# Splitting the SwiGLU step on the Vector engine into two separately scheduled events, for the routed and shared tiles and for the dense last batch

A Trainium2 kernel in raw Bass, reviewed for correctness before it was run.

## The reference

~~~python
import numpy as np
import jax
import jax.numpy as jnp
def _softmax(x, axis=-1):
    return jax.nn.softmax(x, axis=axis)
def _gelu(x):
    return jax.nn.gelu(x, approximate=True)
def _silu(x):
    return jax.nn.silu(x)
def _sigmoid(x):
    return jax.nn.sigmoid(x)
def _layernorm(x, axis=-1, eps=1e-05):
    m = jnp.mean(x, axis=axis, keepdims=True)
    v = jnp.var(x, axis=axis, keepdims=True)
    return (x - m) / jnp.sqrt(v + eps)
def _scatter_add(tgt, idx, src, axis=0):
    return tgt.at[idx].add(src)
def _segment_sum(src, seg, n):
    return jax.ops.segment_sum(src, seg, n)
kernel_name = 'mk_seq_postln_d1_jaxref_r8_7b682f'
def setup_inputs(seed: int=0):
    np.random.seed(seed)
    _w = jnp.asarray
    def _L0_attn_setup():
        import jax, jax.numpy as jnp
        import numpy as np
        D_MODEL = 128
        NUM_HEADS = 16
        D_K = D_MODEL // NUM_HEADS
        ROPE_THETA = 10000.0
        def _apply_rope(t):
            S, dk = (t.shape[-2], t.shape[-1])
            inv_freq = 1.0 / ROPE_THETA ** (jnp.arange(0, dk, 2) / dk)
            angles = jnp.outer(jnp.arange(S), inv_freq)
            cos = jnp.repeat(jnp.cos(angles), 2, axis=-1).astype(t.dtype)
            sin = jnp.repeat(jnp.sin(angles), 2, axis=-1).astype(t.dtype)
            t_even = t[..., 0::2]
            t_odd = t[..., 1::2]
            t_rot = jnp.stack([-t_odd, t_even], axis=-1).reshape(t.shape)
            return t * cos + t_rot * sin
        key = jax.random.key(seed)
        kx, kq, kk, kv, ko = jax.random.split(key, 5)
        B, S = (4, 256)
        std = (2.0 / (D_MODEL + D_MODEL)) ** 0.5
        def w(k):
            return jax.random.truncated_normal(k, -3.0, 3.0, (D_MODEL, D_MODEL), jnp.float32) * std
        return {'x': jax.random.normal(kx, (B, S, D_MODEL), jnp.float32), 'Wq': w(kq), 'Wk': w(kk), 'Wv': w(kv), 'Wo': w(ko)}
    _L0_attn_in = _L0_attn_setup()
    def _L0_ffn_setup():
        import jax, jax.numpy as jnp
        import numpy as np
        D, H, E, K, S = (128, 256, 8, 2, 1)
        B, L = (4, 256)
        key = jax.random.key(seed)
        ks = jax.random.split(key, 9)
        std = 0.02
        return {'x': jax.random.normal(ks[0], (B, L, D), dtype=jnp.float32), 'router_w': jax.random.normal(ks[1], (E, D), dtype=jnp.float32) * std, 'experts_bias': jnp.zeros((E,), dtype=jnp.float32), 'w1': jax.random.normal(ks[2], (E, D, H), dtype=jnp.float32) * std, 'w3': jax.random.normal(ks[3], (E, D, H), dtype=jnp.float32) * std, 'w2': jax.random.normal(ks[4], (E, H, D), dtype=jnp.float32) * std, 'sw1': jax.random.normal(ks[5], (S, D, H), dtype=jnp.float32) * std, 'sw3': jax.random.normal(ks[6], (S, D, H), dtype=jnp.float32) * std, 'sw2': jax.random.normal(ks[7], (S, H, D), dtype=jnp.float32) * std}
    _L0_ffn_in = _L0_ffn_setup()
    _d = {'L0_attn_x': _L0_attn_in['x'], 'L0_attn_Wq': _L0_attn_in['Wq'], 'L0_attn_Wk': _L0_attn_in['Wk'], 'L0_attn_Wv': _L0_attn_in['Wv'], 'L0_attn_Wo': _L0_attn_in['Wo'], 'L0_ffn_router_w': _L0_ffn_in['router_w'], 'L0_ffn_experts_bias': _L0_ffn_in['experts_bias'], 'L0_ffn_w1': _L0_ffn_in['w1'], 'L0_ffn_w3': _L0_ffn_in['w3'], 'L0_ffn_w2': _L0_ffn_in['w2'], 'L0_ffn_sw1': _L0_ffn_in['sw1'], 'L0_ffn_sw3': _L0_ffn_in['sw3'], 'L0_ffn_sw2': _L0_ffn_in['sw2']}
    _x0 = _d['L0_attn_x']
    _d['L0_attn_x'] = jax.random.normal(jax.random.fold_in(jax.random.key(seed), 1), (8, 512, 128), dtype=_x0.dtype)
    del _x0
    return _d
def reference(L0_attn_x, L0_attn_Wq, L0_attn_Wk, L0_attn_Wv, L0_attn_Wo, L0_ffn_router_w, L0_ffn_experts_bias, L0_ffn_w1, L0_ffn_w3, L0_ffn_w2, L0_ffn_sw1, L0_ffn_sw3, L0_ffn_sw2):
    def _L0_attn_ref(x, Wq, Wk, Wv, Wo):
        import jax, jax.numpy as jnp
        import numpy as np
        D_MODEL = 128
        NUM_HEADS = 16
        D_K = D_MODEL // NUM_HEADS
        ROPE_THETA = 10000.0
        def _apply_rope(t):
            S, dk = (t.shape[-2], t.shape[-1])
            inv_freq = 1.0 / ROPE_THETA ** (jnp.arange(0, dk, 2) / dk)
            angles = jnp.outer(jnp.arange(S), inv_freq)
            cos = jnp.repeat(jnp.cos(angles), 2, axis=-1).astype(t.dtype)
            sin = jnp.repeat(jnp.sin(angles), 2, axis=-1).astype(t.dtype)
            t_even = t[..., 0::2]
            t_odd = t[..., 1::2]
            t_rot = jnp.stack([-t_odd, t_even], axis=-1).reshape(t.shape)
            return t * cos + t_rot * sin
        B, S, D = x.shape
        H, dk = (NUM_HEADS, D_K)
        q = jnp.einsum('bsi,io->bso', x, Wq).reshape(B, S, H, dk).swapaxes(1, 2)
        k = jnp.einsum('bsi,io->bso', x, Wk).reshape(B, S, H, dk).swapaxes(1, 2)
        v = jnp.einsum('bsi,io->bso', x, Wv).reshape(B, S, H, dk).swapaxes(1, 2)
        q = _apply_rope(q)
        k = _apply_rope(k)
        scores = jnp.einsum('bhqd,bhkd->bhqk', q, k) / dk ** 0.5
        causal = jnp.tril(jnp.ones((S, S), dtype=bool))
        scores = jnp.where(causal, scores, -jnp.inf)
        attn = jax.nn.softmax(scores, axis=-1)
        out = jnp.einsum('bhqk,bhkd->bhqd', attn, v)
        out = out.swapaxes(1, 2).reshape(B, S, D)
        return jnp.einsum('bsi,io->bso', out, Wo)
    def _L0_ffn_ref(x, router_w, experts_bias, w1, w3, w2, sw1, sw3, sw2):
        import jax, jax.numpy as jnp
        import numpy as np
        D, H, E, K, S = (128, 256, 8, 2, 1)
        B, L = (4, 256)
        b, l, d = x.shape
        xf = x.reshape(-1, d)
        sg = jnp.einsum('td,sdh->tsh', xf, sw1)
        su = jnp.einsum('td,sdh->tsh', xf, sw3)
        shared_out = jnp.einsum('tsh,shd->td', jax.nn.silu(sg) * su, sw2)
        logits = xf @ router_w.T + experts_bias
        rw, sel = jax.lax.top_k(logits, K)
        rw = jax.nn.softmax(rw.astype(jnp.float32), axis=-1).astype(x.dtype)
        cw = (jax.nn.one_hot(sel, E, dtype=x.dtype) * rw[..., None]).sum(axis=1)
        g = jnp.einsum('td,edh->teh', xf, w1)
        u = jnp.einsum('td,edh->teh', xf, w3)
        eo = jax.nn.silu(g) * u
        moe_out = jnp.einsum('te,teh,ehd->td', cw, eo, w2)
        return (moe_out + shared_out).reshape(b, l, d)
    x = L0_attn_x
    x = _layernorm(x + _L0_attn_ref(x, L0_attn_Wq, L0_attn_Wk, L0_attn_Wv, L0_attn_Wo), axis=-1)
    x = _layernorm(x + _L0_ffn_ref(x, L0_ffn_router_w, L0_ffn_experts_bias, L0_ffn_w1, L0_ffn_w3, L0_ffn_w2, L0_ffn_sw1, L0_ffn_sw3, L0_ffn_sw2), axis=-1)
    return x
_drawn_inputs = setup_inputs
def setup_inputs(seed=0):
    import zlib
    import numpy as np
    out = dict(_drawn_inputs(seed))
    spreads = {'L0_ffn_experts_bias': (0.0, 0.8)}
    factors = {'L0_ffn_router_w': 8.0,
     'L0_ffn_w1': 8.0,
     'L0_ffn_w3': 8.0,
     'L0_ffn_w2': 8.0,
     'L0_ffn_sw1': 6.965,
     'L0_ffn_sw3': 6.879,
     'L0_ffn_sw2': 6.885}
    for name, (base, spread) in spreads.items():
        noise = np.random.default_rng([zlib.crc32(name.encode()), seed]).standard_normal(out[name].shape)
        drawn = base * np.exp(spread * noise) if base else spread * noise
        out[name] = jnp.asarray(drawn.astype(out[name].dtype))
    for name, factor in factors.items():
        out[name] = (out[name] * factor).astype(out[name].dtype)
    return out
~~~

## The kernel before

This version passed the check below.

Parts that the change does not touch are left out, as marked.

~~~python
from contextlib import ExitStack
import numpy as np
import concourse.bass as bass
from concourse import mybir
ALU = mybir.AluOpType
ACT = mybir.ActivationFunctionType
F32 = mybir.dt.float32
BF16 = mybir.dt.bfloat16
I32 = mybir.dt.int32
U32 = mybir.dt.uint32
AX_X = mybir.AxisListType.X
P = 128
NEG = -3.0e38
EPS = 1e-5
TWO_ONES = float(np.array([0x3F803F80], np.uint32).view(np.float32)[0])
SLOTS = [(0, 0), (0, 1), (1, 0), (1, 1), (0, 2), (2, 0), (3, 3)]
FIRST = [(6, 1), (0, 1), (2, 1), (5, 1), (1, 1), (3, 1), (0, 0), (1, 0), (4, 0), (4, 1), (2, 0), (3, 0), (5, 0)]
BY_ACT = [(0, 3), (0, 5), (0, 7), (0, 8), (0, 11), (0, 12)]
SORTED = [[0], [1, 2], [3, 4], [5, 6]]
AT = dict(weight_ahead=76.6758, tables=4.6839, fill=-92.6537, fill_step=26.5101, routed0=9.7812, routed1=-2.4771,
          routed2=94.1742, stay=0.5066, values=-6.0437, v=28.6479, rows1=-3.4282, maxima1=-70.9427, heads_T0=-13.9465,
          heads_T1=-146.4493, out_T=8.173, out=-103.0336, ln1_stats=-14.654, ln1=4.2788, x1_T=25.3213, router=35.3098,
          weights=73.6842, load_residual=141.5857, load_x=-38.9539, x_T=-67.1932, project0=-52.9724,
          project1=-59.7359, rope=22.9814, rest=116.8036, low=-83.9468, store_parts=-114.2905, stack0=-83.7348,
          stack1=-47.6884, rows0=-4.6968, maxima0=-79.5766, count=-2.5934, rank=-88.8743, scatter=128.3214,
          scatter_step=0.3553, shared=24.003, shared_step=2.5976, routed=49.6062, margin=1.4161, apart=2.141,
          T=-0.828, tanh=18.0034, glu=-7.352, down=-59.9696, stored=-39.2754, weight_late=17.0329, gather=24.049,
          gather_step=0.0, combine=48.0274, lull_from=-59.7088, lull_to=20.1841, lull=1.5999,
          routed_last_but_one=-1.7702, routed_last=8.4694, apart_last=0.0, gather_last=153.9798,
          gather_step_last=1.0755, combine_last=22.0226, dense=30.4663, dense_step=3.1375, dense_tanh=-11.569,
          dense_glu=66.1028, dense_down=60.2332, dense_mix=-44.1709, dense_weight=-101.7562,
          dense_weight_step=16.4612)
PHASES = 12
LATER = {("act", "T"): (-231.19, -197.78, -432.38, -591.81, -659.48, -656.25, -505.22, -392.93, -156.67, -102.89,
         31.91, -192.47),
         ("act", "dense_tanh"): (259.86, 5.55, 88.3, 123.29, -266.78, 26.21, -94.53, -202.83, -202.46, 138.49, 34.8,
         -229.97),
         ("act", "down"): (503.15, 706.19, 606.53, 390.33, 661.04, 699.08, 784.95, 610.94, 583.32, 497.16, 148.96,
         119.18),
         ("act", "first_act"): (-70.69, -58.42, -81.48, -18.87, -2.13, -35.69, 6.35, -32.88, -52.62, -44.48, -30.03,
# ... lines 41 to 175 left out
         217.7)}
COST = dict(
    pe=dict(x_T=(480, 660), project=(1800, 1970), v=(930, 1080), max_rows=(110, 290), values=(2300, 2390), heads_T=(890, 1060),
            out_T=(490, 630), out=(970, 1160), x1_T=(490, 660), router=(880, 1060), count=(220, 310), rank=(620, 720),
            T=(110, 290), gate=(910, 1080), down=(460, 620), dense_gate=(1720, 1880), dense_down=(1800, 1960), dense_end=(460, 620), score_pair=(235, 410), max_pair=(235, 410)),
    act=dict(x_T=(490, 620), rope=(960, 1080), rest=(960, 1080), store_last=(600, 3600), first_act=(600, 2600), v=(490, 620), values=(490, 620), out=(490, 620),
             x1_T=(490, 620), weights=(110, 220), T=(160, 300), tanh=(275, 410), dense_tanh=(490, 620), down=(173, 300), scores=(480, 620)),
    dve=dict(project=(1200, 1310), max=(690, 800), max_rows=(1085, 1180), rope=(1160, 1250), rest=(1160, 1250),
             low=(1160, 1280), heads_T=(803, 910), ln1_stats=(2120, 2260), ln1=(1030, 1140), router=(1955, 2060),
             weights=(490, 600), count=(560, 660), rank=(1480, 1590), glu=(790, 900), dense_glu=(1280, 1400), mix=(1140, 1260), mix_end=(280, 400), combine=(2340, 2340),
             ln2_stats=(1390, 1510), ln2=(1030, 1140)),
    pool=dict(rope=(2310, 2380), rest=(2090, 2160), low=(2090, 2160), scores=(365, 440), scatter=(1010, 4700),
              gather=(1010, 4700), shared_rows=(415, 480), ln1=(1030, 1090), ln2=(1030, 1090)),
    sp=dict(tables=(1800, 4500), fill=(800, 4500), load_x=(500, 2900), load_residual=(500, 3800), store_parts=(700, 3700), stack=(635, 2900), first=(480, 2500), maxima=(1800, 2950),
            load_rows=(480, 4200), weight=(1000, 4300), store_rows=(480, 3400), out_rows=(480, 3300)))
SMALL = dict(max=0.89, rope=0.55, rest=0.55, low=0.55)
QUARTER = {("dve", "ln2_stats"): 0.36, ("dve", "ln2"): 0.28, ("pool", "ln2"): 0.9, ("sp", "out_rows"): 0.9}
FIRST_ISSUES = 6000
GAP, GAP_LAST, GAP_END = 2600, 1300, 0
HOLD = 1000
SWITCH = 180
HELD = dict(score_pair=4, max_pair=4)
READ = dict(ln1_stats=650, router=450, count=300, rank=900)
PLANNED = []
def build_block(nc, x, wq, wk, wqr, wkr, wv, wo, cos, sin, ident, mask, router, bias, experts, consts, out):
    B, S, D = x.shape
    NE = experts.shape[0]
    E = NE - 1
    W = experts.shape[2]
    H = 16
    DK = D // H
    T = S // P
    SCALE = float(DK) ** -0.5
    KS = 64
    FLAT = len(SLOTS) - 1
    PER_PV = 4
    HH = H // 2
    MAX_UNITS = [[(0, 3, 0)], [(1, 3, 0)], [(0, 2, 0), (0, 0, 3 * P)], [(1, 2, 0), (1, 0, 3 * P)],
                 [(0, 1, 0), (1, 1, 2 * P)]]
    PAIR_UNITS = [[(0, 0, 0)], [(1, 0, 0)], [(0, 1, 0), (0, 3, 3 * P)], [(1, 1, 0), (1, 3, 3 * P)],
                  [(0, 2, 0), (1, 2, 2 * P)]]
    NU = len(PAIR_UNITS)
    NB = NU * (H // 2)
    BLOCKS = H // 4
    LEAD = 3
    GROUPS = H // PER_PV
    UPG = NB // GROUPS
    PRING = 16
    group_of = {s: g for g, members in enumerate(SORTED) for s in members}
    TILES = [2 * len(members) * S // P + E - 1 for members in SORTED]
    NT = max(TILES)
    MOST = max(len(members) for members in SORTED) * T
    LAST, DENSE = B - 1, len(SORTED)
    XQ = 4
    PLACES = 3
    XRING, WRING, YRING, HRING, TRING = 3, 8, 4, 3, 3
    X1RING, ACCRING = 6, 8
    FILL = 3
    FILLS = (NT + FILL - 1) // FILL
# ... lines 235 to 321 left out
    over = NB * LAST + NB
    weighed = max(at for at, _, kind, _ in events if kind == "weight") + 0.01
    for e in range(E):
        at = over + AT["dense"] + AT["dense_step"] * 2 * e
        add(max(over + AT["dense_weight"], weighed) + AT["dense_weight_step"] * e, "weight", DENSE, e)
        for c in range(2):
            now = at + AT["dense_step"] * c
            add(now, "dense_gate", e, c)
            add(now + AT["dense_tanh"], "dense_tanh", e, c)
            add(now + AT["dense_glu"], "dense_glu", e, c)
        if e < E - 1:
            add(at + AT["dense_down"], "dense_down", e)
            add(at + AT["dense_down"] + AT["dense_mix"], "mix", e)
        else:
            for t in range(T):
                add(at + AT["dense_down"] + 0.1 * t, "dense_end", t)
                add(at + AT["dense_down"] + AT["dense_mix"] + 0.1 * t, "mix_end", t)
    end = max(at + AT["dense_down"] + AT["dense_mix"], max(at for at, _, kind, _ in events if kind == "out_rows"))
    for k, kind in enumerate(("ln2_stats", "ln2", "out_rows")):
        for t in range(T):
# ... lines 342 to 344 left out
    steps, last_at = [], None
    for at, _, kind, key in sorted(events):
        if kind == "step":
            last_at = at if last_at is None else max(at, last_at + AT["apart"])
            steps.append((last_at, key))
    for i, (at, key) in enumerate(steps):
        if key[0] == "routed":
            add(at + AT["T"], "T", *key[1:])
        add(at, "gate", i)
        for kind in ("tanh", "glu", "down"):
            add(at + AT[kind], kind, i)
        add(at + AT["stored"], "shared_rows" if key[0] == "shared" else stored_by(key[1])[1], i)
    STEP = [key for _, key in steps]
    step_of = {key: i for i, key in enumerate(STEP)}
    READER = {"out_T": ("act", "out"), "out": ("dve", "ln1_stats"), "max_rows": ("dve", "max_rows"), "router": ("dve", "router"),
              "count": ("dve", "count"), "rank": ("dve", "rank"), "gate": ("dve", "glu"), "project": ("dve", "project"),
              "heads_T": ("dve", "heads_T"), "score_pair": ("act", "scores"), "max_pair": ("dve", "max"),
              "dense_gate": ("dve", "dense_glu"), "dense_down": ("dve", "mix"), "dense_end": ("dve", "mix_end")}
    order_of = {}
    for at, _, kind, key in sorted(events, key=lambda event: event[:2]):
# ... lines 365 to 368 left out
    weight_at = {key: n for n, (_, key) in enumerate(order_of["weight"])}
    shared_at = {i: n for n, i in enumerate(i for i, key in enumerate(STEP) if key[0] == "shared")}
    tiles_in = {g: [(s, t, r) for s in members for t in range(T) for r in range(2)] for g, members in enumerate(SORTED)}
    loads_in = {g: (TILES[g] + XQ - 1) // XQ for g in range(len(SORTED))}
    def uses_of(kind, key):
        engine, reader = READER.get(kind, ("act", kind))
        if kind in ("score_pair", "max_pair"):
            units = [(key[0], 2 * key[1] + pair) for pair in range(2)]
            return [((reader, *unit), (engine, reader, *unit)) for unit in units]
        if kind in ("project", "heads_T", "dense_gate"):
            return [((kind, *key, n), (engine, reader, *key)) for n in range(2)]
        return [((kind, *key), (engine, reader, *key))]
    def weight_read_by(g, k):
        if g < DENSE:
            return ("down", step_of[("routed", g, k)])
        return ("dense_down", k) if k < E - 1 else ("dense_end", T - 1)
    def split(kind, s):
        return [("dve" if s == 0 else "pool", kind, s, n) for n in split_of(s)]
    def stacked_by(s, half):
# ... lines 388 to 397 left out
    def needs(engine, kind, *key):
# ... lines 399 to 458 left out
        if engine == "act":
# ... lines 460 to 465 left out
                return first_needs(*key[1:])
            if kind == "store_last":
                _, g, k = STEP[s]
                return [("act", "down", s)] + [("pool", "gather", g - 2, *tile) for tile in tiles_in.get(g - 2, ()) if k == 0]
            if kind == "out":
                return [("pe", "out_T", s, 0)]
            if kind == "weights":
                return [("dve", "router", s, 0)]
            if kind == "tanh":
                return [("pe", "gate", s), ("dve", "glu", s - 2)]
            if kind == "dense_tanh":
                return [("pe", "dense_gate", *key), ("dve", "dense_glu", s - 1, key[1])]
            if kind == "scores":
                n = NB * s + key[1] - PRING
                return [("pe", "score_pair", s, key[1] // 2), ("pe", "values", n // NB, n % NB // UPG)]
            return [("pe", kind, *key)]
        if engine == "dve":
            if kind == "max":
                return [("pe", "max_pair", s, key[1] // 2)]
            if kind == "rope":
                return [("dve", "project", s, key[1])]
# ... lines 487 to 490 left out
            if kind == "ln1":
                found = [("pool", "ln1", s, 0)]
                if s >= X1RING:
                    g = group_of[s - X1RING]
                    found += [("pool", "scatter", g, *tile) for tile in tiles_in[g]]
                    found += [("pool", "shared_rows", step_of[("shared", s - X1RING, t)]) for t in range(T)]
                return found
            if kind == "weights":
                return [("act", "weights", s, 0)]
            if kind == "glu":
                return [("act", "tanh", s), ("pe", "down", s - HRING)]
            if kind == "combine":
                return [("pool", "gather", group_of[s], s, t, r) for t in range(T) for r in range(2)] + \
                       [("pool", "shared_rows", step_of[("shared", s, t)]) for t in range(T)] + [("dve", "weights", s, 0)]
            if kind == "dense_glu":
                return [("act", "dense_tanh", *key), ("pe", "dense_down", s - 2)]
            if kind == "mix":
                return [("pe", "dense_down", s), ("dve", "weights", LAST, 0)] + \
                       [("pool", "shared_rows", step_of[("shared", LAST, t)]) for t in range(T)]
            if kind == "mix_end":
                return [("pe", "dense_end", s), ("dve", "mix", E - 2)]
            if kind == "ln2_stats":
                return [("dve", "mix_end", key[1]) if s == LAST else ("dve", "combine", *key), ("dve", "ln2", s - 1, T)]
            if kind == "ln2":
                return [("pool", "ln2", *key), ("sp", "out_rows", s - 1, T)]
# ... lines 516 to 576 left out
    def plan():
# ... lines 578 to 606 left out
        while tries:
# ... lines 608 to 612 left out
            for kind, found in queue[engine].items():
# ... lines 614 to 617 left out
                if engine == "pe" and tiled == (kind in ("score_pair", "max_pair")):
                    rank -= AT["stay"]
                if waits[part] or due[part] > now or best is not None and first <= rank:
                    continue
                if kind in ("scatter", "gather"):
# ... lines 623 to 693 left out
    with ExitStack() as ctx:
        def sb(name, shape, dt=F32):
            return ctx.enter_context(nc.sbuf_tensor(name, shape, dt))
        def sem(name):
            return ctx.enter_context(nc.semaphore(name))
# ... lines 699 to 739 left out
        scratch = nc.dram_tensor("parts_scratch", [2, 4, P, S], BF16).ap()
        rows_in = [nc.dram_tensor(f"rows_in{n}", [NT * P, D], F32).ap() for n in range(2)]
        rows_out = [nc.dram_tensor(f"rows_out{n}", [NT * P, D], F32).ap() for n in range(2)]
        ps = ctx.enter_context(nc.psum_tensor("ps", [P, 8, S], F32))
# ... lines 744 to 778 left out
        def full(*use):
            return bank_full[bank_of[use]]
        def free(*use):
            return bank_free[bank_of[use]]
        def filled(*use):
# ... lines 784 to 787 left out
        STACK = 16 * len(SLOTS)
        FIRST_LOADS = 4
        WARM = 10
# ... lines 791 to 806 left out
        def rope_sum(eng, s, n):
            for c in (n,) if n < 2 else range(2):
                for turned in range(2):
                    eng.wait_ge(*drained("project", s, c, turned))
            c = halves(n)
            eng.tensor_tensor(qk[:, c, :], qk[:, c, :], rest[:, c, :], ALU.add).then_inc(qk_sb, 1)
# ... lines 813 to 843 left out
        def store_rows(eng, i):
            _, g, k = STEP[i]
            use = routed_use[(g, k)]
            eng.wait_ge(*drained("down", i))
            if k == 0 and g >= 2:
                for s in SORTED[g - 2]:
# ... lines 850 to 948 left out
        def _(pool):
# ... lines 950 to 972 left out
            def scatter(g, s, t, r):
# ... lines 974 to 981 left out
                pool.indirect_dma_start(
                    out=rows_in[g % 2], out_offset=bass.IndirectOffsetOnAxis(ap=slot[:, r, s, t:t + 1], axis=0),
                    in_=x1[:, s % X1RING, t, :], in_offset=None).then_inc(scattered[g % 2], 16)
            def gather(g, s, t, r):
                if s == SORTED[g][0] and t == 0 and r == 0:
                    for n in range(YRING):
# ... lines 988 to 994 left out
            def add_shared(i):
                _, s, t = STEP[i]
                pool.wait_ge(*drained("down", i))
                if t == 0 and s >= ACCRING:
                    pool.wait_ge(y_sb_done, T * (s - ACCRING + 1))
# ... lines 1000 to 1024 left out
        def _(act):
            def exp_unit(s, v):
# ... lines 1027 to 1031 left out
                act.activation(probs[:, (s * NB + v) % PRING, :], bank("scores", s, v), ACT.Exp, scale=SCALE)\
                   .then_inc(free("scores", s, v), 1)
            def copy_xT(s):
                act.wait_ge(*filled("x_T", s, 0))
                if s >= 2:
                    act.wait_ge(*filled("v", s - 2, 0))
                    for c in range(2):
                        act.wait_ge(*filled("project", s - 2, c, 1))
                act.activation(xT[:, s % 2, :], bank("x_T", s, 0), ACT.Copy).then_inc(free("x_T", s, 0), 1)
            def split_high(s, n):
                if s > 0:
# ... lines 1043 to 1053 left out
            def store_v(s):
# ... lines 1055 to 1059 left out
                act.activation(va[:, :, :, 0:DK], bank("v", s, 0).rearrange("p (t h d) -> p t h d", t=T, h=H),
                               ACT.Copy).then_inc(free("v", s, 0), 1)
            def values_out(s, g):
                act.wait_ge(*filled("values", s, g))
                if g == 0 and s > 0:
                    act.wait_ge(*filled("heads_T", s - 1, 1, 1))
                act.activation(ot[:, g, :], bank("values", s, g), ACT.Copy).then_inc(free("values", s, g), 1)
            def copy_onT(s):
                act.wait_ge(*filled("out_T", s, 0))
                act.activation(onT[:, :], bank("out_T", s, 0), ACT.Copy).then_inc(free("out_T", s, 0), 1)
            def copy_x1T(s):
                act.wait_ge(*filled("x1_T", s, 0))
                if s >= 2:
                    for t in range(T):
                        act.wait_ge(*filled("gate", step_of[("shared", s - 2, t)]))
                act.activation(x1T[:, s % 2, :], bank("x1_T", s, 0), ACT.Copy).then_inc(free("x1_T", s, 0), 1)
            def gap_exp(s):
                act.wait_ge(gap_done, s + 1)
                act.activation(egap[:, :], gap[:, :], ACT.Exp).then_inc(egap_done, 1)
            def copy_rows_T(g, k):
                use = routed_use[(g, k)]
                act.wait_ge(*filled("T", g, k))
                if use >= TRING:
                    act.wait_ge(*filled("gate", step_of[("routed", *routed_key[use - TRING])]))
                act.activation(xgT[:, use % TRING, :], bank("T", g, k)[:, 0:P], ACT.Copy).then_inc(free("T", g, k), 1)
            def half_tanh(i):
                act.wait_ge(*filled("gate", i))
                if i >= 2:
                    act.wait_ge(gate_done, i - 1)
                act.activation(th[:, i % 2, :], bank("gate", i)[:, 0:2 * P], ACT.Tanh, scale=0.5).then_inc(th_done, 1)
            def copy_rows(i):
                act.wait_ge(*filled("down", i))
                if STEP[i][0] == "shared":
                    use = shared_use[i]
                    if use >= 2:
                        act.wait_ge(acc_done, use - 1)
                    act.activation(y_shared[:, use % 2, :], bank("down", i)[:, 0:D], ACT.Copy).then_inc(free("down", i), 1)
                else:
                    use = routed_use[STEP[i][1:]]
                    if use >= YRING:
                        act.wait_ge(rows_stored[use % YRING], 16 * (use // YRING))
                    act.activation(y_routed[:, use % YRING, :], bank("down", i)[:, 0:D], ACT.Copy).then_inc(free("down", i), 1)
            def dense_tanh(e, c):
                n = 2 * e + c
                act.wait_ge(*filled("dense_gate", e, c, 1))
                if e > 0:
                    act.wait_ge(*drained("dense_gate", e - 1, c, 0))
                act.activation(dense_th[:, c, :], bank("dense_gate", e, c, 0), ACT.Tanh, scale=0.5).then_inc(dense_th_done, 1)
            act.wait_ge(setup_p, 1)
            act.activation(egap[:, :], minus_half[:, :], ACT.Exp)
# ... lines 1110 to 1141 left out
        def _(pe):
            def take(*use):
                if nth[use] > 0:
                    pe.wait_ge(free(*use), nth[use])
            def x_transposes(s):
                pe.wait_ge(x_in, s * 16 + 16)
# ... lines 1148 to 1150 left out
                last.then_inc(full("x_T", s, 0), 1)
            def project(s, c):
                pe.wait_ge(*drained("x_T", s, 0))
                for n, w in enumerate(((wq_sb, wqr_sb), (wk_sb, wkr_sb))[c]):
                    take("project", s, c, n)
                    pe.matmul(bank("project", s, c, n), w[:, :], xT[:, s % 2, :], start=True, stop=True)\
                      .then_inc(full("project", s, c, n), 1)
            def project_v(s):
                pe.wait_ge(*drained("x_T", s, 0))
# ... lines 1160 to 1208 left out
            def heads_transposes(s, pair):
                pe.wait_ge(*drained("values", s, GROUPS - 1))
                for n in range(2):
                    t = 2 * pair + n
                    take("heads_T", s, pair, n)
                    for g in range(GROUPS):
                        last = pe.transpose(bank("heads_T", s, pair, n)[:, g * P:(g + 1) * P], ot[:, g, t * P:(t + 1) * P], ident_sb[:, :])
                    last.then_inc(full("heads_T", s, pair, n), 1)
            def out_transposes(s):
                for pair in range(2):
                    for n in range(2):
                        pe.wait_ge(*drained("heads_T", s, pair, n))
                take("out_T", s, 0)
                for t in range(T):
# ... lines 1223 to 1244 left out
            def count_experts(g):
# ... lines 1246 to 1249 left out
                for n, (s, t) in enumerate(tiles):
                    last = pe.matmul(bank("count", g)[0:E, 0:1], both[:, s, t, :], column["ones"][:, 0:1],
                                     start=(n == 0), stop=(n == len(tiles) - 1))
                last.then_inc(full("count", g), 1)
            def rank(g):
                members = SORTED[g]
                n = len(members) * T
# ... lines 1257 to 1268 left out
                pe.matmul(bank("rank", g)[:, MOST * E:MOST * E + E], padded[:, :], column["upto"][0:E, :], start=False, stop=True,
                          skip_group_check=True).then_inc(full("rank", g), 1)
            def rows_transpose(g, k):
                use = rows_use[(g, k // XQ)]
# ... lines 1273 to 1275 left out
            def up_gate(i):
# ... lines 1277 to 1288 left out
                for j in range(4):
                    last = pe.matmul(bank("gate", i)[:, j * P:(j + 1) * P], w[:, j * P:(j + 1) * P], moving,
                                     start=True, stop=True)
                last.then_inc(full("gate", i), 1)
            def down(i):
                if STEP[i][0] == "shared":
                    w = w_shared[:, :]
                else:
                    w = w_tile[:, weight_use[STEP[i][1:]] % WRING, :]
                pe.wait_ge(*drained("gate", i))
                take("down", i)
                for half in range(2):
                    last = pe.matmul(bank("down", i)[:, 0:D], hid[:, i % HRING, half * P:(half + 1) * P],
                                     w[:, (4 + half) * P:(5 + half) * P], start=(half == 0), stop=(half == 1))
                last.then_inc(full("down", i), 1)
            def dense_up_gate(e, c):
                pe.wait_ge(*drained("x1_T", LAST, 0))
                use = weight_use[(DENSE, e)]
                pe.wait_ge(w_here[use % WRING], 16 * (use // WRING + 1))
                for n in range(2):
                    take("dense_gate", e, c, n)
                    pe.matmul(bank("dense_gate", e, c, n), w_tile[:, use % WRING, (2 * n + c) * P:(2 * n + c + 1) * P],
                              x1T[:, LAST % 2, :], start=True, stop=True).then_inc(full("dense_gate", e, c, n), 1)
            def dense_rows(into, e, t):
                use = weight_use[(DENSE, e)]
# ... lines 1314 to 1316 left out
                return last
            def dense_down(e):
                for c in range(2):
                    pe.wait_ge(*drained("dense_gate", e, c, 1))
                take("dense_down", e)
                for t in range(T):
                    last = dense_rows(bank("dense_down", e)[:, t * P:(t + 1) * P], e, t)
                last.then_inc(full("dense_down", e), 1)
            def dense_end(t):
                for c in range(2):
                    pe.wait_ge(*drained("dense_gate", E - 1, c, 1))
                take("dense_end", t)
                dense_rows(bank("dense_end", t)[:, 0:P], E - 1, t).then_inc(full("dense_end", t), 1)
# ... lines 1330 to 1379 left out
        def _(dve):
            def link(ins, semaphore, value):
                ins.then_inc(semaphore, 1)
                dve.wait_ge(semaphore, value)
            def rope_products(s, c):
                if s > 0:
                    dve.wait_ge(part2, split_count(s - 1, 0))
                for n, (dst, table) in enumerate(((qk, cos_sb), (rest, sin_sb))):
                    dve.wait_ge(*filled("project", s, c, n))
                    dve.tensor_tensor(dst[:, c, :], bank("project", s, c, n), table[:, :], ALU.mult)\
                       .then_inc(free("project", s, c, n), 1)
            def max_unit(s, u):
                use = max_use[(s, u)]
# ... lines 1393 to 1396 left out
                for k, i, at in MAX_UNITS[b]:
                    h, w = HH * (block // 2) + HH // 2 * pair + 2 * (block % 2) + k, i * P + P
                    ins = dve.tensor_tensor_reduce(sums[:, use % 2, at:at + w], bank("max", s, u)[:, at:at + w],
                                                   mask_sb[:, S - w:S], -1.0, 3.0e38, ALU.add, ALU.min,
                                                   negmax[:, h:h + 1, i])
                ins.then_inc(free("max", s, u), 1)
            def split_max(s, half):
                k = 2 * s + half
# ... lines 1405 to 1410 left out
                link(dve.tensor_copy(mparts[:, 1, :], mrest[:, :]), max_chain, 3 * k + 3)
                dve.tensor_tensor(mparts[:, 2, :], mrest[:, :], mparts[:, 1, :], ALU.subtract).then_inc(free("max_rows", s, half), 1)
            def normalize(s, pair):
                for n in range(2):
                    dve.wait_ge(*filled("heads_T", s, pair, n))
                    oq = bank("heads_T", s, pair, n).rearrange("p (h c) -> p h c", c=32)
                    ins = dve.reciprocal(rden[:, 2 * pair + n, :], oq[:, :, DK])
                link(ins, rden_done, 2 * s + pair + 1)
                for n in range(2):
                    t = 2 * pair + n
                    oq = bank("heads_T", s, pair, n).rearrange("p (h c) -> p h c", c=32)
                    dve.tensor_tensor(on[:, t, :].rearrange("p (h d) -> p h d", d=DK), oq[:, :, 0:DK],
                                      rden[:, t, :].rearrange("p (h o) -> p h o", o=1).broadcast_to([P, H, DK]),
                                      ALU.mult).then_inc(free("heads_T", s, pair, n), 1)
            def layernorm_stats(n, rows, src, st, m, ve, chain, var_sem):
                for t in range(rows.start, rows.stop):
# ... lines 1427 to 1432 left out
            def layernorm_end(n, rows, src, m, rs, rstd_sem, dst, dst_sem):
                dve.wait_ge(rstd_sem, n + 1)
                for t in range(rows.start, rows.stop):
                    dve.tensor_scalar(dst[:, t, :], src[:, t, :], m[:, t, 0:1], rs[:, t:t + 1],
                                      ALU.subtract, ALU.mult).then_inc(dst_sem, 1)
            def layernorm1_stats(s):
                dve.wait_ge(*filled("out", s, 0))
# ... lines 1440 to 1449 left out
            ROUTE = 6
# ... lines 1451 to 1474 left out
            def route_weights(s):
# ... lines 1476 to 1478 left out
                if s < LAST:
                    dve.tensor_tensor(rw[:, s, :, 1], rw[:, s, :, 0], egap[:, :], ALU.mult).then_inc(rw_done, 1)
                    return
                link(dve.tensor_tensor(rw[:, s, :, 1], rw[:, s, :, 0], egap[:, :], ALU.mult), rw_done, s + 1)
# ... lines 1483 to 1486 left out
            def pad_counts(g):
                n = len(SORTED[g]) * T
                dve.wait_ge(*filled("count", g))
                link(dve.tensor_tensor(above[:, 0:n], bank("count", g)[0:E, 0:1].broadcast_to([E, n]), column["thr"][0:E, 0:n], ALU.is_gt),
                     *drained("count", g))
# ... lines 1492 to 1494 left out
            def place_rows(g):
                members = SORTED[g]
                n = len(members) * T
                s0, s1 = members[0], members[-1] + 1
                dve.wait_ge(*filled("rank", g))
                ranks = bank("rank", g)[:, 0:n * E].rearrange("p (n e) -> p n e", e=E)
                for r in range(2):
# ... lines 1502 to 1506 left out
                    dve.tensor_reduce(slot_f[:, r, 0:n], place[:, r, 0:n, :], AX_X, ALU.add)
                link(dve.tensor_reduce(expert_f[:, 0:TILES[g]], reached[:, 0:TILES[g], :], AX_X, ALU.add), slot_chain, g + 1)
                for r in range(2):
                    ins = dve.tensor_copy(slot[:, r, s0:s1, :].rearrange("p s t -> p (s t)"), slot_f[:, r, 0:n])
                ins.then_inc(slot_done, 1)
                dve.tensor_scalar(expert[:, g % 2, 0:TILES[g]], expert_f[:, 0:TILES[g]], float(E - 1), None, ALU.min)\
                   .then_inc(expert_done, 1)
            def gated(i):
                dve.wait_ge(th_done, i + 1)
                both_halves = bank("gate", i)
                link(dve.scalar_tensor_tensor(out=gate[:, i % 2, :], in0=th[:, i % 2, :], scalar=1.0, in1=both_halves[:, 0:2 * P],
                                              op0=ALU.add, op1=ALU.mult), gate_done, i + 1)
                if i >= HRING:
                    dve.wait_ge(*filled("down", i - HRING))
                if STEP[i][0] == "shared":
                    dve.scalar_tensor_tensor(out=hid[:, i % HRING, :], in0=gate[:, i % 2, :], scalar=0.5, in1=both_halves[:, 2 * P:4 * P],
                                             op0=ALU.mult, op1=ALU.mult).then_inc(free("gate", i), 1)
                else:
                    dve.tensor_tensor(hid[:, i % HRING, :], gate[:, i % 2, :], both_halves[:, 2 * P:4 * P], ALU.mult)\
                       .then_inc(free("gate", i), 1)
            def dense_gated(e, c):
                n = 2 * e + c
                dve.wait_ge(dense_th_done, n + 1)
                link(dve.scalar_tensor_tensor(out=dense_gate[:, c, :], in0=dense_th[:, c, :], scalar=1.0,
                                              in1=bank("dense_gate", e, c, 0), op0=ALU.add, op1=ALU.mult),
                     *drained("dense_gate", e, c, 0))
                if e >= 2:
                    dve.wait_ge(*filled("dense_down", e - 2))
                dve.tensor_tensor(dense_hid[:, 2 * (e % 2) + c, :], dense_gate[:, c, :], bank("dense_gate", e, c, 1), ALU.mult)\
                   .then_inc(free("dense_gate", e, c, 1), 1)
            def mix(e, t, rows):
                return dve.scalar_tensor_tensor(out=acc[:, LAST % ACCRING, t, :], in0=rows, scalar=cw[:, 0, t, e:e + 1],
                                                in1=acc[:, LAST % ACCRING, t, :], op0=ALU.mult, op1=ALU.add)
            def mix_tiles(e):
                dve.wait_ge(*filled("dense_down", e))
                dve.wait_ge(acc_done, T * (LAST + 1))
                if e > 0:
                    dve.wait_ge(*drained("dense_down", e - 1))
                for t in range(T):
                    ins = mix(e, t, bank("dense_down", e)[:, t * P:(t + 1) * P])
                ins.then_inc(free("dense_down", e), 1)
            def mix_end(t):
                dve.wait_ge(*filled("dense_end", t))
                dve.wait_ge(*drained("dense_down", E - 2))
                link(mix(E - 1, t, bank("dense_end", t)[:, 0:P]), *drained("dense_end", t))
            def combine(s):
                dve.wait_ge(gathered[s % 2], 16 * 2 * T * (s // 2 + 1))
                dve.wait_ge(acc_done, T * (s + 1))
# ... lines 1555 to 1568 left out
            for kind, key in line("dve"):
# ... lines 1570 to 1590 left out
                    layernorm1_end(key[0])
                elif kind == "router":
                    route(key[0])
                elif kind == "weights":
                    route_weights(key[0])
                elif kind == "count":
                    pad_counts(*key)
                elif kind == "rank":
                    place_rows(*key)
                elif kind == "glu":
                    gated(*key)
                elif kind == "combine":
                    combine(key[0])
                elif kind == "dense_glu":
                    dense_gated(*key)
                elif kind == "mix":
                    mix_tiles(*key)
                elif kind == "mix_end":
                    mix_end(*key)
                elif kind == "ln2_stats":
                    layernorm2_stats(*key)
                elif kind == "ln2":
                    layernorm2_end(*key)
_INS = ["x", "wq", "wk", "wqr", "wkr", "wv", "wo", "cos", "sin", "ident", "mask", "router", "bias", "experts", "consts"]
def kernel(L0_attn_x, L0_attn_Wq, L0_attn_Wk, L0_attn_Wv, L0_attn_Wo, L0_ffn_router_w, L0_ffn_experts_bias,
# ... lines 1616 to 1619 left out
    B, S, D = L0_attn_x.shape
    H, E = 16, L0_ffn_w1.shape[0]
# ... lines 1622 to 1637 left out
    wide = lambda row: np.tile(np.asarray(row, np.float32), (P, 1))
# ... lines 1639 to 1654 left out
    args = [nc.dram_tensor(f"in_{k}", arrays[f"in_{k}"].shape, mybir.dt.from_np(arrays[f"in_{k}"].dtype),
                           kind="ExternalInput").ap() for k in _INS]
    out = nc.dram_tensor("out", (B, S, D), F32, kind="ExternalOutput").ap()
# ... lines 1658 to 1661 left out
~~~

## The change

Each gated-FFN step previously ran as one Vector event: the multiply by (tanh + 1), a wait for its own result, then the multiply by the up half. The change makes these two events, `gated` and `glu` (with `dense_gated` and `dense_glu` for the last batch), each with its own cost, priority and dependencies. The planner can then fill the latency between the two products with other Vector work. ScalarE may also reuse its tanh buffer, and TensorE the dense gate bank, as soon as the first product is done.

~~~diff
--- before.py
+++ after.py
@@ -23,13 +23,13 @@
           weights=73.6842, load_residual=141.5857, load_x=-38.9539, x_T=-67.1932, project0=-52.9724,
           project1=-59.7359, rope=22.9814, rest=116.8036, low=-83.9468, store_parts=-114.2905, stack0=-83.7348,
           stack1=-47.6884, rows0=-4.6968, maxima0=-79.5766, count=-2.5934, rank=-88.8743, scatter=128.3214,
           scatter_step=0.3553, shared=24.003, shared_step=2.5976, routed=49.6062, margin=1.4161, apart=2.141,
-          T=-0.828, tanh=18.0034, glu=-7.352, down=-59.9696, stored=-39.2754, weight_late=17.0329, gather=24.049,
+          T=-0.828, tanh=18.0034, gated=-7.352, glu=-7.352, down=-59.9696, stored=-39.2754, weight_late=17.0329, gather=24.049,
           gather_step=0.0, combine=48.0274, lull_from=-59.7088, lull_to=20.1841, lull=1.5999,
           routed_last_but_one=-1.7702, routed_last=8.4694, apart_last=0.0, gather_last=153.9798,
           gather_step_last=1.0755, combine_last=22.0226, dense=30.4663, dense_step=3.1375, dense_tanh=-11.569,
-          dense_glu=66.1028, dense_down=60.2332, dense_mix=-44.1709, dense_weight=-101.7562,
+          dense_gated=66.1028, dense_glu=66.1028, dense_down=60.2332, dense_mix=-44.1709, dense_weight=-101.7562,
           dense_weight_step=16.4612)
 PHASES = 12
 LATER = {("act", "T"): (-231.19, -197.78, -432.38, -591.81, -659.48, -656.25, -505.22, -392.93, -156.67, -102.89,
          31.91, -192.47),
@@ -181,9 +181,9 @@
     act=dict(x_T=(490, 620), rope=(960, 1080), rest=(960, 1080), store_last=(600, 3600), first_act=(600, 2600), v=(490, 620), values=(490, 620), out=(490, 620),
              x1_T=(490, 620), weights=(110, 220), T=(160, 300), tanh=(275, 410), dense_tanh=(490, 620), down=(173, 300), scores=(480, 620)),
     dve=dict(project=(1200, 1310), max=(690, 800), max_rows=(1085, 1180), rope=(1160, 1250), rest=(1160, 1250),
              low=(1160, 1280), heads_T=(803, 910), ln1_stats=(2120, 2260), ln1=(1030, 1140), router=(1955, 2060),
-             weights=(490, 600), count=(560, 660), rank=(1480, 1590), glu=(790, 900), dense_glu=(1280, 1400), mix=(1140, 1260), mix_end=(280, 400), combine=(2340, 2340),
+             weights=(490, 600), count=(560, 660), rank=(1480, 1590), gated=(335, 455), glu=(335, 430), dense_gated=(600, 720), dense_glu=(600, 700), mix=(1140, 1260), mix_end=(280, 400), combine=(2340, 2340),
              ln2_stats=(1390, 1510), ln2=(1030, 1140)),
     pool=dict(rope=(2310, 2380), rest=(2090, 2160), low=(2090, 2160), scores=(365, 440), scatter=(1010, 4700),
               gather=(1010, 4700), shared_rows=(415, 480), ln1=(1030, 1090), ln2=(1030, 1090)),
     sp=dict(tables=(1800, 4500), fill=(800, 4500), load_x=(500, 2900), load_residual=(500, 3800), store_parts=(700, 3700), stack=(635, 2900), first=(480, 2500), maxima=(1800, 2950),
@@ -327,8 +327,9 @@
         for c in range(2):
             now = at + AT["dense_step"] * c
             add(now, "dense_gate", e, c)
             add(now + AT["dense_tanh"], "dense_tanh", e, c)
+            add(now + AT["dense_gated"], "dense_gated", e, c)
             add(now + AT["dense_glu"], "dense_glu", e, c)
         if e < E - 1:
             add(at + AT["dense_down"], "dense_down", e)
             add(at + AT["dense_down"] + AT["dense_mix"], "mix", e)
@@ -350,9 +351,9 @@
     for i, (at, key) in enumerate(steps):
         if key[0] == "routed":
             add(at + AT["T"], "T", *key[1:])
         add(at, "gate", i)
-        for kind in ("tanh", "glu", "down"):
+        for kind in ("tanh", "gated", "glu", "down"):
             add(at + AT[kind], kind, i)
         add(at + AT["stored"], "shared_rows" if key[0] == "shared" else stored_by(key[1])[1], i)
     STEP = [key for _, key in steps]
     step_of = {key: i for i, key in enumerate(STEP)}
@@ -374,9 +375,11 @@
         engine, reader = READER.get(kind, ("act", kind))
         if kind in ("score_pair", "max_pair"):
             units = [(key[0], 2 * key[1] + pair) for pair in range(2)]
             return [((reader, *unit), (engine, reader, *unit)) for unit in units]
-        if kind in ("project", "heads_T", "dense_gate"):
+        if kind == "dense_gate":
+            return [((kind, *key, n), ("dve", ("dense_gated", "dense_glu")[n], *key)) for n in range(2)]
+        if kind in ("project", "heads_T"):
             return [((kind, *key, n), (engine, reader, *key)) for n in range(2)]
         return [((kind, *key), (engine, reader, *key))]
     def weight_read_by(g, k):
         if g < DENSE:
@@ -471,11 +474,11 @@
                 return [("pe", "out_T", s, 0)]
             if kind == "weights":
                 return [("dve", "router", s, 0)]
             if kind == "tanh":
-                return [("pe", "gate", s), ("dve", "glu", s - 2)]
+                return [("pe", "gate", s), ("dve", "gated", s - 2)]
             if kind == "dense_tanh":
-                return [("pe", "dense_gate", *key), ("dve", "dense_glu", s - 1, key[1])]
+                return [("pe", "dense_gate", *key), ("dve", "dense_gated", s - 1, key[1])]
             if kind == "scores":
                 n = NB * s + key[1] - PRING
                 return [("pe", "score_pair", s, key[1] // 2), ("pe", "values", n // NB, n % NB // UPG)]
             return [("pe", kind, *key)]
@@ -496,15 +499,19 @@
                     found += [("pool", "shared_rows", step_of[("shared", s - X1RING, t)]) for t in range(T)]
                 return found
             if kind == "weights":
                 return [("act", "weights", s, 0)]
+            if kind == "gated":
+                return [("act", "tanh", s), ("dve", "glu", s - 2)]
             if kind == "glu":
-                return [("act", "tanh", s), ("pe", "down", s - HRING)]
+                return [("dve", "gated", s), ("pe", "down", s - HRING)]
             if kind == "combine":
                 return [("pool", "gather", group_of[s], s, t, r) for t in range(T) for r in range(2)] + \
                        [("pool", "shared_rows", step_of[("shared", s, t)]) for t in range(T)] + [("dve", "weights", s, 0)]
+            if kind == "dense_gated":
+                return [("act", "dense_tanh", *key), ("dve", "dense_glu", s - 1, key[1])]
             if kind == "dense_glu":
-                return [("act", "dense_tanh", *key), ("pe", "dense_down", s - 2)]
+                return [("dve", "dense_gated", *key), ("pe", "dense_down", s - 2)]
             if kind == "mix":
                 return [("pe", "dense_down", s), ("dve", "weights", LAST, 0)] + \
                        [("pool", "shared_rows", step_of[("shared", LAST, t)]) for t in range(T)]
             if kind == "mix_end":
@@ -1512,25 +1519,27 @@
                 dve.tensor_scalar(expert[:, g % 2, 0:TILES[g]], expert_f[:, 0:TILES[g]], float(E - 1), None, ALU.min)\
                    .then_inc(expert_done, 1)
             def gated(i):
                 dve.wait_ge(th_done, i + 1)
-                both_halves = bank("gate", i)
-                link(dve.scalar_tensor_tensor(out=gate[:, i % 2, :], in0=th[:, i % 2, :], scalar=1.0, in1=both_halves[:, 0:2 * P],
-                                              op0=ALU.add, op1=ALU.mult), gate_done, i + 1)
+                dve.scalar_tensor_tensor(out=gate[:, i % 2, :], in0=th[:, i % 2, :], scalar=1.0, in1=bank("gate", i)[:, 0:2 * P],
+                                         op0=ALU.add, op1=ALU.mult).then_inc(gate_done, 1)
+            def hidden(i):
+                dve.wait_ge(gate_done, i + 1)
                 if i >= HRING:
                     dve.wait_ge(*filled("down", i - HRING))
+                up = bank("gate", i)[:, 2 * P:4 * P]
                 if STEP[i][0] == "shared":
-                    dve.scalar_tensor_tensor(out=hid[:, i % HRING, :], in0=gate[:, i % 2, :], scalar=0.5, in1=both_halves[:, 2 * P:4 * P],
+                    dve.scalar_tensor_tensor(out=hid[:, i % HRING, :], in0=gate[:, i % 2, :], scalar=0.5, in1=up,
                                              op0=ALU.mult, op1=ALU.mult).then_inc(free("gate", i), 1)
                 else:
-                    dve.tensor_tensor(hid[:, i % HRING, :], gate[:, i % 2, :], both_halves[:, 2 * P:4 * P], ALU.mult)\
-                       .then_inc(free("gate", i), 1)
+                    dve.tensor_tensor(hid[:, i % HRING, :], gate[:, i % 2, :], up, ALU.mult).then_inc(free("gate", i), 1)
             def dense_gated(e, c):
                 n = 2 * e + c
                 dve.wait_ge(dense_th_done, n + 1)
-                link(dve.scalar_tensor_tensor(out=dense_gate[:, c, :], in0=dense_th[:, c, :], scalar=1.0,
-                                              in1=bank("dense_gate", e, c, 0), op0=ALU.add, op1=ALU.mult),
-                     *drained("dense_gate", e, c, 0))
+                dve.scalar_tensor_tensor(out=dense_gate[:, c, :], in0=dense_th[:, c, :], scalar=1.0,
+                                         in1=bank("dense_gate", e, c, 0), op0=ALU.add, op1=ALU.mult).then_inc(free("dense_gate", e, c, 0), 1)
+            def dense_hidden(e, c):
+                dve.wait_ge(*drained("dense_gate", e, c, 0))
                 if e >= 2:
                     dve.wait_ge(*filled("dense_down", e - 2))
                 dve.tensor_tensor(dense_hid[:, 2 * (e % 2) + c, :], dense_gate[:, c, :], bank("dense_gate", e, c, 1), ALU.mult)\
                    .then_inc(free("dense_gate", e, c, 1), 1)
@@ -1596,14 +1605,18 @@
                 elif kind == "count":
                     pad_counts(*key)
                 elif kind == "rank":
                     place_rows(*key)
+                elif kind == "gated":
+                    gated(*key)
                 elif kind == "glu":
-                    gated(*key)
+                    hidden(*key)
                 elif kind == "combine":
                     combine(key[0])
+                elif kind == "dense_gated":
+                    dense_gated(*key)
                 elif kind == "dense_glu":
-                    dense_gated(*key)
+                    dense_hidden(*key)
                 elif kind == "mix":
                     mix_tiles(*key)
                 elif kind == "mix_end":
                     mix_end(*key)
~~~

## The check

The check is the build for the chip, then a run in the instruction-level simulator with its race detector on. The run must end, and the outputs must be finite and agree with the reference within bounds. The ways it can end:

A. it passes
B. a data race: two accesses to the same memory (SBUF, PSUM or DRAM) that nothing orders, a PSUM bank conflict among them
C. a semaphore race: a wait that different increments can meet, or an increment or clear that is not ordered with a wait and can change what the wait sees
D. deadlock or hang: instructions wait on each other for ever, whether the build finds the cycle, the simulator stops, or the run times out
E. NaN or inf turns up in an output or on the way
F. wrong values: finite, but they differ from the reference by more than the check allows
G. a read of memory that was never written or still holds another tile's data, or an access out of bounds
H. the build refuses the kernel: no space, an operand or instruction that the hardware rules do not allow, or a check of the builder such as low-precision accumulation
I. the chip stops the program with an error

## The review, before the run

**Least trusted: reuse of `gate[:, i % 2, :]` and `dense_gate[:, c, :]`.**
- `gated(i)` overwrites the slot that `hidden(i-2)` read. Its only explicit wait is `dve.wait_ge(th_done, i + 1)`.
- The old self-wait after `gated(i-1)` came later than `hidden(i-2)` in the Vector stream, so it proved that read complete. Now the wait is `dve.wait_ge(gate_done, i + 1)` inside `hidden`.
- With order gated(i), gated(i+1), hidden(i), hidden(i+1), gated(i+2), no Vector self-wait proves `hidden(i)` finished. `hidden(i+1)` waits for gated(i+1), which was issued earlier.
- `half_tanh(i+2)` waits `gate_done >= i+1`, which covers only gated(i).
- If TensorE runs `down(i)` before `up_gate(i+2)`, the order is closed: `down` waits `drained("gate", i)`. That is the usual order, but nothing visible fixes it.
- What remains is an earlier read and a later write on one in-order engine. `needs` pins their program order: `gated` returns `("dve", "glu", s - 2)`, and `dense_gated` returns `("dve", "dense_glu", s - 1, key[1])`.
- VectorE is a strict FIFO streaming inputs before results, so a later write should not overtake an earlier read. The stale case the Trainium skill measures (VectorE: DVE Perf Modes) is read-after-write. A detector demanding a semaphore here would report a race.

**Read-after-write on the products.**
- `gate` is written with `.then_inc(gate_done, 1)` and read after `gate_done >= i+1`. There is one increment per step, in step order. Safe.
- `dense_gate` is written with an increment of `free("dense_gate", e, c, 0)`. `dense_hidden` waits `drained("dense_gate", e, c, 0)`, the same pair the old `link` used. Later frees of that bank only raise the count. Safe.

**`th` and `dense_th`.** ScalarE rewrites `th[:, i % 2]` after `gate_done >= i-1`, so gated(i-2) has read it. `dense_tanh` waits for the drain of (e-1, c, 0). The planner entries now name `gated` and `dense_gated`, matching these waits.

**PSUM banks.**
- The `gate` bank is read by tanh, then gated, then hidden. Only hidden increments `free("gate", i)`, and READER still names `glu`. No early refill.
- Dense bank 0 is last read by `dense_gated` and bank 1 by `dense_glu`. `uses_of` maps n=0 and n=1 to those two. Each bank gets one free per use, as before.
- Tanh and gated touch the same bank but are ordered by `th_done` or `dense_th_done`. No ACT/DVE collision.

**`hid` and `dense_hid`.** `hidden(i)` waits `filled("down", i - HRING)` with HRING=3. `dense_hidden` waits `filled("dense_down", e - 2)` for its two-deep ring. TensorE still waits for the second product through `drained("gate", i)` and `drained("dense_gate", e, c, 1)`.

**Deadlock.** Each new runtime wait has a planner need: glu on gated and down(s-3), gated on tanh, tanh on gate and gated(s-2). The gated need on glu(s-2) points backwards and adds no cycle. Negative indices already occurred in the old `s - HRING` and `s - 1` needs.

**Dispatch and planner tables.** All four kinds have a branch, an AT entry and a COST entry. LATER gains no entry for the new kinds. A lookup without a default would stop the build, and that code is not shown. A default would only shift priorities, though it could make gated run ahead of glu and produce the order above.

**Numerics and shapes.** Operands, scalars (1.0 and 0.5), slices and dtypes are identical. Nothing new is read before it is written.

The decision turns on whether same-engine write-after-read counts as ordered. Program order is enforced and the hardware direction is benign, so passing is somewhat more likely.

A 0.54, B 0.33, C 0.02, D 0.04, E 0.01, F 0.02, G 0.01, H 0.03, I 0.00

Forecast: A.

## The result

The version failed with a data race.

~~~text
RaceCondition: Single-core race (core 0)
WRITE(gate) without proper synchronization with prior op READ(gate) which is DVE instruction #813, but this WRITE is only synchronized with DVE instructions through #812.
Prior Instruction I-11439 : DVE TensorScalarPtr wait:S[bank_full2]>=47 out=[dt.float32@hid_set+256:[[768, 128], [1, 256]]] in=[dt.float32@gate_set+256:[[512, 128], [1, 256]], 0.5, dt.float32@ps_set+3840:[[4096, 128], [1, 256]]] op0=AluOpType.mult reverse0=False op1=AluOpType.mult reverse1=False apply_transpose=False is_tensor_scalar_addr=False is_scalar_tensor_tensor=True is_tensor_tensor_scan=False negate_second_output=False  update:S[bank_free7]++1
Current Instruction I-11448 : DVE TensorScalarPtr wait:S[th_done]>=22 out=[dt.float32@gate_set+256:[[512, 128], [1, 256]]] in=[dt.float32@th_set+256:[[512, 128], [1, 256]], 1, dt.float32@ps_set+512:[[4096, 128], [1, 256]]] op0=AluOpType.add reverse0=False op1=AluOpType.mult reverse1=False apply_transpose=False is_tensor_scalar_addr=False is_scalar_tensor_tensor=True is_tensor_tensor_scan=False negate_second_output=False  update:S[gate_done]++1
~~~

## The repair

A later version passed the same check. Against the failing version:

~~~diff
--- before.py
+++ after.py
@@ -1514,33 +1514,37 @@
                     dve.tensor_reduce(slot_f[:, r, 0:n], place[:, r, 0:n, :], AX_X, ALU.add)
                 link(dve.tensor_reduce(expert_f[:, 0:TILES[g]], reached[:, 0:TILES[g], :], AX_X, ALU.add), slot_chain, g + 1)
                 for r in range(2):
                     ins = dve.tensor_copy(slot[:, r, s0:s1, :].rearrange("p s t -> p (s t)"), slot_f[:, r, 0:n])
                 ins.then_inc(slot_done, 1)
                 dve.tensor_scalar(expert[:, g % 2, 0:TILES[g]], expert_f[:, 0:TILES[g]], float(E - 1), None, ALU.min)\
                    .then_inc(expert_done, 1)
             def gated(i):
                 dve.wait_ge(th_done, i + 1)
+                if i >= 2:
+                    dve.wait_ge(*drained("gate", i - 2))
                 dve.scalar_tensor_tensor(out=gate[:, i % 2, :], in0=th[:, i % 2, :], scalar=1.0, in1=bank("gate", i)[:, 0:2 * P],
                                          op0=ALU.add, op1=ALU.mult).then_inc(gate_done, 1)
             def hidden(i):
                 dve.wait_ge(gate_done, i + 1)
                 if i >= HRING:
                     dve.wait_ge(*filled("down", i - HRING))
                 up = bank("gate", i)[:, 2 * P:4 * P]
                 if STEP[i][0] == "shared":
                     dve.scalar_tensor_tensor(out=hid[:, i % HRING, :], in0=gate[:, i % 2, :], scalar=0.5, in1=up,
                                              op0=ALU.mult, op1=ALU.mult).then_inc(free("gate", i), 1)
                 else:
                     dve.tensor_tensor(hid[:, i % HRING, :], gate[:, i % 2, :], up, ALU.mult).then_inc(free("gate", i), 1)
             def dense_gated(e, c):
                 n = 2 * e + c
                 dve.wait_ge(dense_th_done, n + 1)
+                if e > 0:
+                    dve.wait_ge(*drained("dense_gate", e - 1, c, 1))
                 dve.scalar_tensor_tensor(out=dense_gate[:, c, :], in0=dense_th[:, c, :], scalar=1.0,
                                          in1=bank("dense_gate", e, c, 0), op0=ALU.add, op1=ALU.mult).then_inc(free("dense_gate", e, c, 0), 1)
             def dense_hidden(e, c):
                 dve.wait_ge(*drained("dense_gate", e, c, 0))
                 if e >= 2:
                     dve.wait_ge(*filled("dense_down", e - 2))
                 dve.tensor_tensor(dense_hid[:, 2 * (e % 2) + c, :], dense_gate[:, c, :], bank("dense_gate", e, c, 1), ALU.mult)\
                    .then_inc(free("dense_gate", e, c, 1), 1)
             def mix(e, t, rows):
~~~

## Which parts matter

Each of these was run through the same check:

- only the part of the repair at lines 1523 to 1523 (from `dve.scalar_tensor_tensor(out=gate[:, i % 2, :], in0=th[:, i % 2, :], s`) of the failing version: failed with a data race ("RaceCondition: Single-core race (core 0) / WRITE(probs) without proper synchronization with prior op READ(probs) which is DVE instruction #1850, but this WRITE is only synchronized with DVE instructions through #1849. / Prior Instruction I-13177 : DVE TensorTensor wait:S[bank_full5]>=147 out=[dt.float32@probs_set+3072:[[8192, 128], [1, 512]]] in=[dt.float32@probs_set+1024:[[8192, 128], [1, 512]], dt.float32@ps_set+2048:[[4096, 128], [1, 512]]] op=AluOpType.mult  update:S[bank_free4]++1")
- only the part of the repair at lines 1538 to 1538 (from `dve.scalar_tensor_tensor(out=dense_gate[:, c, :], in0=dense_th[:, c, :`) of the failing version: failed with a data race, as before

## Why

The fault is the move of the wait that `link` placed directly after the first product into the second, separately scheduled event. In some planner orders it left nothing to prove that `hidden(i - 2)` has finished reading `gate[:, i % 2, :]` before `gated(i)` writes that slot again.

The message can be decoded.
- The current instruction waits for `th_done` at 22. `gated(i)` waits for `i + 1`, so this is step 21. It writes `gate_set+256`, which is slot 21 % 2 = 1.
- The prior instruction reads the same slot and multiplies by 0.5. It is therefore `hidden` of a shared step.
- It writes `hid_set+256`, slot 1 of three. An odd step with remainder 1 modulo 3 fits 19, the last odd step before 21.
- Its PSUM operand, `ps_set+3840`, is 7 × 512 + 256, the up half of bank 7. It frees `bank_free7`. Step 21 uses bank 1, so refilling bank 1 does not by itself wait for step 19's release.

In the old code `gated` issued its first product, waited for it, and then issued the second. With steps in order, the wait in step 20 came after step 19's second product in the Vector stream. It therefore covered that read before step 21.

In the new code none of the other waits covers it.
- `gated(21)` waits only for `th_done`. `half_tanh(21)` waits for `gate_done` at 20, which is `gated(19)` and not `hidden(19)`.
- `hidden(20)` waits for `gated(20)`. That proves `hidden(19)` finished only if `gated(20)` was issued after it and `hidden(20)` before `gated(21)`. The planner may choose otherwise.
- `down(19)` waits for `drained("gate", 19)`. That would help if TensorE ran it before `up_gate(21)`. The report shows that no such chain reached the write.

The planner's need `("dve", "glu", s - 2)` fixes the issue order only. The checker wanted a completion, and it found one through instruction #812 while the read was #813.

The dense path has the same gap. `dense_gated(e, c)` rewrites `dense_gate[:, c, :]`, which `dense_hidden(e - 1, c)` reads. Besides the filled bank, `dense_tanh` waits only for the drain of half 0, which the first product gives, as it did before the change.

The repair has two parts, and the runs show that both are needed.
- With only `dve.wait_ge(*drained("gate", i - 2))`, the report moves to `probs`. The prior read there is a DVE multiply reading `probs_set+1024` and bank 4 and writing `probs_set+3072`. This fits `dense_hidden`, with the dense buffers lying in the storage of `probs`; the lines that would show this are left out.
- With only `dve.wait_ge(*drained("dense_gate", e - 1, c, 1))`, the check fails as before.

Each wait is on the semaphore that the reading instruction itself increments on completion. The repair therefore supplies the missing order rather than hiding the report. The planner already placed each awaited reader earlier in the stream, so the waits add no cycle. The cost and offset entries and the READER and `uses_of` mappings are unchanged by the repair. They can influence which order the planner picks.

The evidence does not settle the exact interleaving of steps 19 to 21, nor which instruction #812 is. It also does not settle whether forcing `gated` and `hidden` to alternate would have passed (not run).

## On a chip

Nothing shown settles whether a chip would be harmed. The Trainium skill (page "VectorE: DVE Perf Modes") measures stale data for a same-engine read after a write without a semaphore, but gives no case of a later Vector write overtaking an earlier Vector read. The failure that the runs show is the checker's objection.

## The review in hindsight

The review named the cause and chose another letter. It listed the reuse of `gate` and `dense_gate` as least trusted, gave a workable bad order, and noted that "A detector demanding a semaphore here would report a race." It then gave A 0.54 and B 0.33.

The step that went wrong was to let "a later write should not overtake an earlier read" answer a check that runs a race detector. That argument concerns the hardware. The `link` helper follows a Vector instruction with a Vector wait on its own semaphore, so this kernel did not treat queue order as completion throughout.

On `down(i)` before `up_gate(i+2)` the review was right: it wrote "That is the usual order", said that nothing visible fixes it, and did not rest the forecast on it. `HRING` of 3 lets `down` lag, and the bank numbers in the report show no shared bank.

The deadlock paragraph checked that "Each new runtime wait has a planner need". The reverse check points at the gap: the needs `("dve", "glu", s - 2)` and `("dve", "dense_glu", s - 1, key[1])` have no matching `wait_ge` in `gated` or `dense_gated`. The review had stated these needs, and that `th_done` is the only explicit wait of `gated`, but took program order as likely to be enough.

## What to carry to other kernels

When one event with an internal wait is split into two that a planner may interleave, list everything the old wait proved about earlier instructions, not only the value it waited for. Check planner needs against runtime waits in both directions, because a need that protects a reused buffer fixes only the issue order. This race detector asks for a wait or an explicit drain even between a compute instruction's read and a later compute instruction's write on the same engine, as here on the Vector engine. Check every path that received the same edit: here the routed and shared path and the dense path each failed without its own wait.
